# A change to a kernel

A Trainium2 kernel in raw Bass. Each change is traced through the code before it is run; then its result is given, and at the end why.

## The inputs

From the reference program:

~~~python
kernel_name = 'mk_flamingo_gated_d1_seqx_r4_8be621'
~~~

The reference program's inputs, by name, type and shape:

~~~text
x: float32 [16, 128, 512]
ctx_1024: float32 [16, 128, 256]
fside_BxSx2_0: float32 [16, 128, 2]
g_xattn: float32 [1]
g_ffn: float32 [1]
L0_xattn_Wq: float32 [512, 512]
L0_xattn_Wkv: float32 [256, 1024]
L0_xattn_Wout: float32 [512, 512]
L0_xattn_bout: float32 [512]
L0_ffn_gate_w: float32 [16, 512]
L0_ffn_w1: float32 [16, 704, 512]
L0_ffn_w2: float32 [16, 512, 352]
L0_ffn_shared_w1: float32 [1408, 512]
L0_ffn_shared_w2: float32 [512, 704]
~~~

## The kernel

This version passes the check below. Parts that the changes do not touch are left out, as marked.

~~~python
from contextlib import ExitStack
import concourse.bass as bass
from concourse import mybir
F32 = mybir.dt.float32
F32R = mybir.dt.float32r
I32 = mybir.dt.int32
U32 = mybir.dt.uint32
ALU = mybir.AluOpType
ACT = mybir.ActivationFunctionType
AX = mybir.AxisListType
P = 128
BATCHES = 16
D = 512
DC = D // P
CTX = 256
CC = CTX // P
HEADS = 32
HD = D // HEADS
ANG = 8
GROUPS = 8
TOKENS = BATCHES * P
EXPERTS = 16
TOPK = 6
WIDTH = 352
WC = [(0, 128), (128, 128), (256, 96)]
SHARED = 2
BLOCK = 128
SLOTS = 2
CAP = TOKENS + BLOCK
ROWS = EXPERTS * CAP + 2 * BLOCK
BLOCKS = TOKENS * TOPK // BLOCK + EXPERTS - 1
TILES = BLOCKS + BATCHES
STEPS = BLOCKS + SHARED * BATCHES
ROW_W = D
ROW = D + EXPERTS
T_EXPERT, T_ROW, T_W1, T_W2, T_N = 0, 1, 2, 3, 4
EPS = 1e-5
SCALE = HD ** -0.5
TWO_PI = 6.283185307179586
TWO_PI_HI = 6.28125
NEWTON = 3
RSQRT_BITS = 1597463007.0
ROUND = 12582912.0
C_ID, C_UP, C_ONE = 0, 128, 256
C_IOTA = 384
C_CAP = C_IOTA + 16
C_THR = C_CAP + 16
C_TRI = C_THR + 16
C_TURN = C_TRI + 256
C_EVEN = C_TURN + 16
C_ODD = C_EVEN + 1
C_P = C_ODD + 1
C_DUMP = C_P + 1
C_FREQ = C_DUMP + 1
C_N = C_FREQ + 8
def constants():
# ... lines 57 to 71 left out
    c[:, C_FREQ:C_FREQ + 8] = np.tile(np.float32(10000.0) ** (-np.arange(4, dtype=np.float32) / 4), 2)
    return c
def need(eng, sem, value):
    if isinstance(value, int) and value <= 0:
        return
    eng.wait_ge(sem, value)
def waits_apart(eng, passed, *waits):
    for sem, v in waits:
        need(eng, sem, v)
    if any(not isinstance(v, int) for _, v in waits):
        eng.sem_inc(passed, 1)
class Chain:
    def __init__(self, eng, sem, per, block):
        self.eng, self.sem, self.per, self.base, self.k = eng, sem, per, block * per, 0
    def step(self, instruction):
        self.k += 1
        instruction.then_inc(self.sem, 1)
    def sync(self, passed=None, *others):
        if passed:
            waits_apart(self.eng, passed, (self.sem, self.base + self.k), *others)
        else:
            need(self.eng, self.sem, self.base + self.k)
    def end(self):
        assert self.k == self.per, (self.k, self.per)
def rounds(eng, blocks, depth, peeled, one_round):
    def place(r, k):
        return (r - k, (r - k) % 2, (r - k) // 2)
    for r in list(range(peeled)):
        one_round(lambda k: place(r, k) if 0 <= r - k < blocks else None)
    with eng.Fori(peeled // 2, blocks // 2) as i:
        for r in range(2):
            one_round(lambda k: (2 * i + (r - k), (r - k) % 2, i + (r - k) // 2))
    for r in range(blocks, blocks + depth - 1):
        one_round(lambda k: place(r, k) if 0 <= r - k < blocks else None)
def build(nc, x, ctx_t, pos, wq, wkv, wout, bout, gates, gate_w, w1, w2, cf, out):
    rows = nc.dram_tensor("expert_rows", (ROWS, ROW), F32, kind="Internal").ap()
    y_rows = nc.dram_tensor("y_rows", (BLOCKS * BLOCK, D), F32, kind="Internal").ap()
    x1_rows = nc.dram_tensor("x1_rows", (BATCHES, P, D), F32, kind="Internal").ap()
    x2_rows = nc.dram_tensor("x2_rows", (BATCHES, P, D), F32, kind="Internal").ap()
    table_dram = nc.dram_tensor("block_table", (BLOCKS, T_N), I32, kind="Internal").ap()
    with ExitStack() as whole:
        def sb(stack, name, shape, dt=F32):
            return stack.enter_context(nc.sbuf_tensor(name, shape, dt))
        def twice(stack, raw_name, lo_name, shape):
            with nc.sbuf_tensor(raw_name, shape, F32) as raw:
                pass
            return raw, sb(stack, lo_name, shape, F32R)
        def sem(name):
            return whole.enter_context(nc.semaphore(name))
        bank = [whole.enter_context(nc.psum_tensor(f"bank{i}", [P, 512], F32)) for i in range(8)]
# ... lines 122 to 139 left out
        def load_w(eng, e):
            eng.dma_start(w1_raw[:], w1[e]).then_inc(w1_in, 16)
            eng.dma_start(w2_raw[:, 0:2, :], w2[e, 0:2].rearrange("c p n -> p c n")).then_inc(w2_in, 16)
            eng.dma_start(w2_raw[0:96, 2, :], w2[e, 2, 0:96]).then_inc(w2_in, 16)
        def split_w1(pool, e):
            s = slice(e % SLOTS * WIDTH, (e % SLOTS + 1) * WIDTH)
            halves = [slice(0, WIDTH), slice(WIDTH, 2 * WIDTH)]
            pool.wait_ge(w1_in, 16 * (e + 1))
            for d in range(DC):
                for half in range(2):
                    nc.gpsimd.tensor_copy(w1_hi[d][half][:, s], w1_raw[:, d, halves[half]]).then_inc(w_hi_made, 1)
            for d in range(DC):
                pool.wait_ge(w_hi_made, 11 * e + 2 * d + 2)
                for half in range(2):
                    nc.gpsimd.tensor_tensor(w1_lo[d][half][:, s], w1_raw[:, d, halves[half]],
                                            w1_hi[d][half][:, s].bitcast(F32), ALU.subtract).then_inc(w1_made, 1)
        def split_w2(pool, e):
            s = slice(e % SLOTS * D, (e % SLOTS + 1) * D)
            pool.wait_ge(w2_in, 32 * (e + 1))
            for c, (_, m) in enumerate(WC):
                nc.gpsimd.tensor_copy(w2_hi[c][0:m, s], w2_raw[0:m, c, :]).then_inc(w_hi_made, 1)
            pool.wait_ge(w_hi_made, 11 * (e + 1))
            for c, (_, m) in enumerate(WC):
                nc.gpsimd.tensor_tensor(w2_lo[c][0:m, s], w2_raw[0:m, c, :], w2_hi[c][0:m, s].bitcast(F32),
                                        ALU.subtract).then_inc(w2_made, 1)
        def load_after_split(pool, e):
            pool.wait_ge(w1_made, 8 * e)
            pool.wait_ge(w2_made, 3 * e)
            load_w(nc.gpsimd, e)
# ... lines 169 to 174 left out
def phase_a(nc, sb, sem, bank, const, ident, table, table_dram, table_p, table_in, ends_i, pad_at, pads_out,
            slots_all, y_step, tanh2, scattered, load_w, split_w1, split_w2, load_after_split, twice,
            x, ctx_t, pos, wq, wkv, wout, bout, gates, gate_w, cf, rows, x1_rows, x2_rows):
    with ExitStack() as st:
        def t(name, shape, dt=F32):
            return sb(st, name, shape, dt)
        def two(name, shape, dt=F32):
            return [sb(st, f"{name}{j}", shape, dt) for j in range(2)]
        w_hi = t("w_hi", [P, 6144], F32R)
        w_raw, w_lo = twice(st, "w_raw", "w_lo", [P, 6144])
# ... lines 185 to 208 left out
        q_rope, k_rope = q_cos, k_cos
        v_one = two("v_one", [P, HEADS, HD + 1])
        q_t = two("q_t", [P, DC, P])
        k_t = two("k_t", [P, DC, 2, P])
        smax = two("smax", [P, 4])
        soft = two("soft", [P, 4, P])
        ang, turn = (w[:].rearrange("p a b -> p (a b)")[:, 0:2 * BATCHES * ANG]
                     .rearrange("p (t b a) -> p t b a", t=2, b=BATCHES) for w in soft)
        soft_t = two("soft_t", [P, 4, P])
        rsum = t("rsum", [P, HEADS])
        attn = t("attn", [P, HEADS, HD])
        ot0, at_hi = twice(st, "ot0", "at_hi", [P, DC, P])
        ot1, at_lo = twice(st, "ot1", "at_lo", [P, DC, P])
        ot = (ot0, ot1)
        proj = attn[:].rearrange("p h d -> p (h d)")
        x1 = t("x1", [P, D])
        stats2 = t("stats2", [P, 6])
        mean2 = t("mean2", [P, 2])
        rstd2 = t("rstd2", [P, 1])
        row = two("row", [P, ROW])
# ... lines 229 to 236 left out
        cnt, nblk, ends, past, past_end = (t(n, [P, EXPERTS]) for n in ("cnt", "nblk", "ends", "past", "past_end"))
        over, ends3 = (w[:].rearrange("p a b -> p (a b)")[:, 0:256].rearrange("p (a b) -> p a b", a=EXPERTS) for w in soft)
        tb = t("tb", [P, 8])
        pad_zeros = v_one[0][:].rearrange("p h d -> p (h d)")[:, 0:ROW]
# ... lines 241 to 255 left out
        v_done, qt_mm, qt_done, kt_mm, kt_done = (sem(n) for n in ("v_done", "qt_mm", "qt_done", "kt_mm", "kt_done"))
        score_mm, shifted, exp_done, prob_mm, prob_done, pv_mm = (
            sem(n) for n in ("score_mm", "shifted", "exp_done", "prob_mm", "prob_done", "pv_mm"))
        attn_done, at_mm, at_hi_done, at_lo_done, o_mm, x1_done = (
            sem(n) for n in ("attn_done", "at_mm", "at_hi_done", "at_lo_done", "o_mm", "x1_done"))
        x1_out = sem("x1_out")
        var2, rstd2_done, row_done, x2_mm, x2_hi_done, x2_lo_done, gate_mm = (
            sem(n) for n in ("var2", "rstd2_done", "row_done", "x2_mm", "x2_hi_done", "x2_lo_done", "gate_mm"))
        gneg_done, gexp_done, mask_done, rank_mm, slot_done, wrow_done = (
            sem(n) for n in ("gneg_done", "gexp_done", "mask_done", "rank_mm", "slot_done", "wrow_done"))
        slots_kept = sem("slots_kept")
        chain_tail, chain_gate, chain_place, rope_q_chain, rope_k_chain = (
            sem(n) for n in ("chain_tail", "chain_gate", "chain_place", "rope_q_chain", "rope_k_chain"))
        stats1_done, smax_done = sem("stats1_done"), sem("smax_done")
        res_in, seen_done = sem("res_in"), sem("seen_done")
        count_mm, table_chain, table_done, table_out, pad_init, pads_done = (
            sem(n) for n in ("count_mm", "table_chain", "table_done", "table_out", "pad_init", "pads_done"))
        x2_out = [sem(f"x2_out{j}") for j in range(2)]
        gate_cols, rank_cols = bank[1][:, 0:2 * EXPERTS], bank[1][:, 2 * EXPERTS:3 * EXPERTS]
        neg_half, vpos, newt = t("neg_half", [P, 1]), t("vpos", [P, 1]), t("newt", [P, 1])
        newton1, newton2 = sem("newton1"), sem("newton2")
        passed_v, passed_p, passed_sp = sem("passed_v"), sem("passed_p"), sem("passed_sp")
        ot_done, half_read = [sem(f"ot_done{k}") for k in range(2)], sem("half_read")
        ot_mm, psum_zeros = sem("ot_mm"), sem("psum_zeros")
        TAIL_STEPS, GATE_STEPS = 6, 9
        block = st.enter_context(nc.Block(no_gpsimd_drain=True))
        LOAD, PROJECT, ATTEND, TAIL, PLACE = range(5)
        DEPTH, PEELED = 5, 6
        def earlier(at, u, back):
            return (at(ATTEND), u - back) if u >= back else (at(TAIL), u - back + GROUPS)
        @block.sync
        def _(sp):
            sp.dma_start(x_sb[0][:], x[0]).then_inc(x_in[0], 16)
            sp.dma_start(w_raw[:, 0:2048], wq).then_inc(w_in["q"], 16)
            sp.dma_start(const[:], cf).then_inc(small_in, 16)
            sp.dma_start(pos_in[:], pos).then_inc(small_in, 16)
            sp.dma_start(gate2[:], gates).then_inc(small_in, 16)
            sp.dma_start(bout_b[:], bout).then_inc(small_in, 16)
            sp.dma_start(gate_raw[:], gate_w).then_inc(small_in, 16)
            def first_pads(experts):
                for e in experts:
                    first = sp.value_load(pad_at[0:1, e:e + 1], min_val=e * CAP, max_val=e * CAP + TOKENS)
                    sp.dma_start(rows[bass.ds(first, P), :], pad_zeros).then_inc(pads_out[0], 16)
            def one_round(at):
                if at(LOAD):
                    b, j, n = at(LOAD)
                    waits_apart(sp, passed_sp, (xn_done, b - 1))
                    waits_apart(sp, passed_sp, (c_lo_done, b))
                    if not (isinstance(b, int) and b == 0):
# ... lines 305 to 334 left out
        def _(pool):
# ... lines 336 to 341 left out
            def pairs(out_t, cos, sin, chain, done, b):
                o = out_t[:].rearrange("p (a c) -> p a c", c=2)
                c = cos[:].rearrange("p (a c) -> p a c", c=2)
                s = sin[:].rearrange("p (a c) -> p a c", c=2)
                g.tensor_tensor(o[:, :, 0], c[:, :, 0], s[:, :, 1], ALU.subtract).then_inc(chain, 1)
                need(pool, chain, b + 1)
                g.tensor_tensor(o[:, :, 1], s[:, :, 0], c[:, :, 1], ALU.add).then_inc(done, 1)
            def rsqrt(stat, y, chain_sem, done, b):
                ch = Chain(pool, chain_sem, 2 + 3 * NEWTON, b)
                ch.step(g.tensor_scalar(neg_half[:], stat[:, 1:2], EPS, -0.5, ALU.add, ALU.mult))
                ch.sync(passed_p)
                ch.step(g.tensor_scalar(vpos[:], neg_half[:], -2.0, None, ALU.mult))
                ch.sync(passed_p)
                ch.step(g.tensor_scalar(y[:].bitcast(I32), vpos[:].bitcast(I32), -0.5, RSQRT_BITS, ALU.mult, ALU.add))
                ch.sync()
                for k in range(NEWTON):
                    ch.step(g.tensor_tensor(newt[:], y[:], y[:], ALU.mult))
                    ch.sync(passed_p)
                    ch.step(g.tensor_scalar(newt[:], newt[:], neg_half[:, 0:1], 1.5, ALU.mult, ALU.add))
                    ch.sync()
                    last = g.tensor_tensor(y[:], y[:], newt[:], ALU.mult)
                    if k < NEWTON - 1:
                        ch.step(last)
                        ch.sync()
                    else:
                        last.then_inc(done, 1)
                ch.end()
            def scatter(b, j, n):
                waits_apart(pool, passed_p, (slot_done, b + 1), (wrow_done, b + 1))
                for k in range(TOPK):
                    g.indirect_dma_start(rows, bass.IndirectOffsetOnAxis(slots[j][:, k:k + 1], 0), row[j][:], None)\
                        .then_inc(scattered[j], 16)
            def early_weights(r):
                if r == 0:
                    pool.wait_ge(w_hi_done, 1)
                    load_w(nc.gpsimd, 0)
                if r in (2, 4):
                    split_w1(pool, r // 4)
                if r in (3, 5):
                    split_w2(pool, r // 4)
                    load_after_split(pool, r // 4 + 1)
            def one_round(at):
# ... lines 384 to 399 left out
                if at(PLACE):
                    if isinstance(at(PLACE)[0], int) and at(PLACE)[0] == BATCHES - 1:
                        pool.wait_ge(pv_mm, GROUPS * BATCHES)
                        g.memset(pad_zeros, 0.0).then_inc(pad_init, 1)
                    scatter(*at(PLACE))
# ... lines 405 to 407 left out
        @block.scalar
        def _(act):
            a = nc.scalar
            act.wait_ge(small_in, 16 * 5)
            a.activation(tanh2[:], gate2[:], ACT.Tanh).then_inc(tanh_done, 1)
            def split_weights(name):
                lo, hi = parts[name]
                act.wait_ge(w_in[name], 16)
                a.activation(w_hi[:, lo:hi], w_raw[:, lo:hi], ACT.Copy).then_inc(w_hi_done, 1)
            def first_work(u):
                if u == 0:
                    act.wait_ge(angles, 7)
                    a.activation(sincos[:], turn[:], ACT.Sin).then_inc(sincos_done, 1)
                    split_weights("kv")
                if u == 1:
                    split_weights("o")
                    a.activation(gate_hi, gate_raw[:], ACT.Copy).then_inc(w_hi_done, 1)
            def attend(at, u):
                if at(ATTEND):
                    b = at(ATTEND)[0]
                    act.wait_ge(shifted, b * GROUPS + u + 1)
                    a.activation(soft[u % 2][:], soft[u % 2][:], ACT.Exp, scale=SCALE).then_inc(exp_done, 1)
                of, v = earlier(at, u, 1)
                if of:
                    b = of[0]
                    act.wait_ge(prob_mm, b * GROUPS + v + 1)
                    need(act, pv_mm, b * GROUPS + v - 1)
                    a.activation(soft_t[v % 2][:].rearrange("p c n -> p (c n)"), bank[4 + v % 2][:], ACT.Copy)\
                        .then_inc(prob_done, 1)
            def one_round(at):
                for u in range(GROUPS):
                    if at(PROJECT) and u == 0:
                        b = at(PROJECT)[0]
                        act.wait_ge(xt_mm, b + 1)
                        need(act, q_mm, b)
                        a.activation(xt_hi[:].rearrange("p c n -> p (c n)"), bank[0][:], ACT.Copy)\
                            .then_inc(xt_hi_done, 1)
                    if at(TAIL) and u == 3:
                        b = at(TAIL)[0]
                        act.wait_ge(at_mm, b + 1)
                        need(act, o_mm, b)
                        a.activation(at_hi[:].rearrange("p c n -> p (c n)"), bank[1][:], ACT.Copy)\
                            .then_inc(at_hi_done, 1)
                    if at(PROJECT) and u == 5:
                        b, j, n = at(PROJECT)
                        act.wait_ge(qt_mm, b + 1)
                        need(act, score_mm, (b - 1) * GROUPS)
                        a.activation(q_t[j][:].rearrange("p c n -> p (c n)"), bank[0][:], ACT.Copy)\
                            .then_inc(qt_done, 1)
                    if at(PROJECT) and u == 7:
                        b, j, n = at(PROJECT)
                        act.wait_ge(v_mm, b + 1)
                        need(act, pv_mm, (b - 1) * GROUPS)
                        act.wait_ge(ones_done, 2)
                        a.activation(v_one[j][:, :, 0:HD], bank[0][:].rearrange("p (h d) -> p h d", h=HEADS),
                                     ACT.Copy).then_inc(v_done, 1)
                    attend(at, u)
                    if at(PROJECT) and u == 5:
                        b, j, n = at(PROJECT)
                        act.wait_ge(kt_mm, b + 1)
                        need(act, score_mm, (b - 1) * GROUPS)
                        k4 = bank[0][:].rearrange("p (c n) -> p c n", c=DC)
                        a.activation(k_t[j][:, :, 0, :], k4, ACT.Copy, scale=const[:, C_EVEN:C_EVEN + 1])\
                            .then_inc(kt_done, 1)
                        a.activation(k_t[j][:, :, 1, :], k4, ACT.Copy, scale=const[:, C_ODD:C_ODD + 1])\
                            .then_inc(kt_done, 1)
                    if at(ATTEND) and u == 5:
                        b = at(ATTEND)[0]
                        act.wait_ge(pv_mm, b * GROUPS + 4)
                        need(act, o_mm, b)
                        a.activation(ot[0][:].rearrange("p c n -> p (c n)"), bank[6][:], ACT.Copy)\
                            .then_inc(ot_done[0], 1)
                    if at(TAIL) and u == 1:
                        b = at(TAIL)[0]
                        act.wait_ge(pv_mm, (b + 1) * GROUPS)
                        need(act, o_mm, b)
                        a.activation(ot[1][:].rearrange("p c n -> p (c n)"), bank[7][:], ACT.Copy)\
# ... lines 485 to 501 left out
                    if at(PLACE) and u == 2:
                        b = at(PLACE)[0]
                        act.wait_ge(gneg_done, b + 1)
                        a.activation(gexp[:], logits[:], ACT.Exp, bias=gneg[:, 0:1],
                                     accum_out=gsum[:, 0:1]).then_inc(gexp_done, 1)
            rounds(act, BATCHES, DEPTH, PEELED, one_round)
        @block.tensor
        def _(pe):
            def three(dst, lhs, rhs, chunks, lhs_at, rhs_at):
                n = 0
                for c in range(chunks):
                    for l, r in ((0, 0), (0, 1), (1, 0)):
                        last = nc.tensor.matmul(dst, lhs_at(lhs[l], c), rhs_at(rhs[r], c),
                                                start=(n == 0), stop=(n == 3 * chunks - 1))
                        n += 1
                return last
            def four_transposes(dst, src):
                for c in range(DC):
                    last = nc.tensor.transpose(dst[:, c * P:(c + 1) * P], src[:, c * P:(c + 1) * P], ident)
                return last
            xt, ct, at_parts, x2 = (xt_hi, xt_lo), (c_hi, c_lo), (at_hi, at_lo), (x2_hi, x2_lo)
            pe.wait_ge(small_in, 16 * 5)
            pe.wait_ge(ones_done, 2)
            def scores(at, u):
                if at(ATTEND):
                    b, j, n = at(ATTEND)
                    if u == 0:
                        pe.wait_ge(qt_done, b + 1)
                        pe.wait_ge(kt_done, 2 * (b + 1))
                    r = 32 * (u % 4)
                    need(pe, shifted, b * GROUPS + u - 1)
                    for c in range(2):
                        ch = 2 * (u // 4) + c
                        last = nc.tensor.matmul(bank[2 + u % 2][:, c * 2 * P:(c + 1) * 2 * P],
                                                q_t[j][r:r + 32, ch, :],
                                                k_t[j][r:r + 32, ch].rearrange("p e n -> p (e n)"),
                                                start=True, stop=True)
                    last.then_inc(score_mm, 1)
            def probs(at, u):
                of, v = earlier(at, u, 1)
                if of:
                    b = of[0]
                    pe.wait_ge(exp_done, b * GROUPS + v + 1)
                    need(pe, prob_done, b * GROUPS + v - 1)
                    for h in range(4):
                        last = nc.tensor.transpose(bank[4 + v % 2][:, h * P:(h + 1) * P], soft[v % 2][:, h, :], ident)
                    last.then_inc(prob_mm, 1)
            def values(at, u):
                of, v = earlier(at, u, 2)
                if of:
                    b, j, n = of
                    pe.wait_ge(prob_done, b * GROUPS + v + 1)
                    if v == 0:
                        need(pe, half_read, b)
                        if isinstance(b, int) and b == 0:
                            pe.wait_ge(psum_zeros, 2)
                    if v == 4:
                        need(pe, attn_done, b)
                    for i in range(4):
                        h = (2 * (v // 4) + i // 2) * 8 + (v % 4) * 2 + i % 2
                        last = nc.tensor.matmul(bank[6 + v // 4][32 * i:32 * i + HD + 1, (v % 4) * P:(v % 4 + 1) * P],
                                                v_one[j][:, h, :], soft_t[v % 2][:, i, :], start=True, stop=True)
                    last.then_inc(pv_mm, 1)
            def project(u, b, j, n):
                if u == 0:
                    pe.wait_ge(xn_done, b + 1)
                    need(pe, v_done, b)
                    four_transposes(bank[0], xn).then_inc(xt_mm, 1)
                if u == 1:
                    if isinstance(b, int) and b == 0:
                        pe.wait_ge(w_lo_done, 1)
                    pe.wait_ge(xt_lo_done, b + 1)
                    three(bank[0][:], xt, q_w, DC, lambda t, c: t[:, c, :], lambda w, c: w[:, c, :]).then_inc(q_mm, 1)
                if u == 2:
                    if isinstance(b, int) and b == 0:
                        pe.wait_ge(w_lo_done, 2)
                    pe.wait_ge(c_lo_done, b + 1)
                    pe.wait_ge(q_rot, 2 * (b + 1))
                    three(bank[0][:], ct, kv_w, CC, lambda t, c: t[:, c, :], lambda w, c: w[:, c, 0:D])\
                        .then_inc(k_mm, 1)
                if u == 4:
# ... lines 583 to 585 left out
            def project_late(u, b, j, n):
                if u == 5:
                    pe.wait_ge(k_rope_done, b + 1)
                    pe.wait_ge(qt_done, b + 1)
                    four_transposes(bank[0], k_rope).then_inc(kt_mm, 1)
                if u == 7:
                    pe.wait_ge(kt_done, 2 * (b + 1))
                    three(bank[0][:], ct, kv_w, CC, lambda t, c: t[:, c, :], lambda w, c: w[:, c, D:2 * D])\
                        .then_inc(v_mm, 1)
            def tail(u, b, j, n):
                if u in (0, 2):
                    pe.wait_ge(ot_done[u // 2], b + 1)
                    four_transposes(bank[6 + u // 2], ot[u // 2][:].rearrange("p c n -> p (c n)")).then_inc(ot_mm, 1)
            def transpose_values(b, j, n):
                pe.wait_ge(attn_done, b + 1)
                need(pe, x2_lo_done, b)
                need(pe, gexp_done, b)
                four_transposes(bank[1], attn[:].rearrange("p h d -> p (h d)")).then_inc(at_mm, 1)
            def project_out(b, j, n):
                if isinstance(b, int) and b == 0:
                    pe.wait_ge(w_lo_done, 3)
                pe.wait_ge(at_lo_done, b + 1)
                three(bank[1][:], at_parts, o_w, DC, lambda t, c: t[:, c, :], lambda w, c: w[:, c, :])\
                    .then_inc(o_mm, 1)
            def transpose_row(b, j, n):
                pe.wait_ge(row_done, b + 1)
                need(pe, seen_done, b)
                four_transposes(bank[1], row[j]).then_inc(x2_mm, 1)
            def gate_logits(b, j, n):
                pe.wait_ge(x2_lo_done, b + 1)
                if isinstance(b, int) and b == 0:
                    pe.wait_ge(w_lo_done, 4)
                for c in range(DC):
                    nc.tensor.matmul(gate_cols, x2_hi[:, c, :], gate_both[:, c, :], start=(c == 0), stop=False)
                    last = nc.tensor.matmul(gate_cols[:, 0:EXPERTS], x2_lo[:, c, :], gate_hi[:, c, :],
                                            start=False, stop=(c == DC - 1))
                last.then_inc(gate_mm, 1)
            def rank(b):
                pe.wait_ge(mask_done, b + 1)
                need(pe, seen_done, b)
                need(pe, slot_done, b)
                nc.tensor.matmul(rank_cols, const[:, C_UP:C_UP + P], mask[:], start=True, stop=False)
                nc.tensor.matmul(rank_cols, const[:, C_ONE:C_ONE + P], seen[:], start=False, stop=True)\
                    .then_inc(rank_mm, 1)
            def count():
                pe.wait_ge(seen_done, BATCHES)
                nc.tensor.matmul(rank_cols, const[:, C_ONE:C_ONE + P], seen[:], start=True, stop=True)\
                    .then_inc(count_mm, 1)
            def one_round(at):
                for u in range(GROUPS):
                    if at(TAIL) and u == 3:
                        transpose_values(*at(TAIL))
# ... lines 638 to 666 left out
        def _(dve):
            v = nc.vector
            def first_angles():
                dve.wait_ge(small_in, 16 * 5)
                for p in range(2):
                    o = ang[:, 0, :, 4 * p:4 * p + 4]
                    v.tensor_tensor(o, pos_in[:, :, p:p + 1].to_broadcast([P, BATCHES, 4]),
                                    const[:, None, C_FREQ:C_FREQ + 4].to_broadcast([P, BATCHES, 4]), ALU.mult)\
                        .then_inc(angles, 1)
                dve.wait_ge(angles, 2)
# ... lines 677 to 687 left out
            def split_weights(n, name):
                lo, hi = parts[name]
                dve.wait_ge(w_hi_done, n + 1)
                v.tensor_tensor(w_lo[:, lo:hi], w_raw[:, lo:hi], w_hi[:, lo:hi].bitcast(F32), ALU.subtract)\
                    .then_inc(w_lo_done, 1)
            def first_work(at, u):
# ... lines 694 to 706 left out
                if at(PROJECT) and at(PROJECT)[0] == 1:
                    if u == 2:
                        split_weights(2, "o")
                        dve.wait_ge(w_hi_done, 4)
                        v.tensor_tensor(gate_lo, gate_raw[:], gate_hi.bitcast(F32), ALU.subtract)\
                            .then_inc(w_lo_done, 1)
            def rotate(src, cos_o, sin_o, b, done):
                s4 = src.rearrange("p (h a c) -> p h a c", h=HEADS, c=2)
                for k, dst in ((1, cos_o), (0, sin_o)):
                    one = sincos[:, k, bass.ds(b, 1), :].rearrange("p o a -> p (o a)")
                    last = v.tensor_tensor(dst[:].rearrange("p (h a c) -> p h a c", h=HEADS, c=2), s4,
                                           one[:, None, :, None].to_broadcast([P, HEADS, ANG, 2]), ALU.mult)
                    last.then_inc(done, 1)
            def load(u, b, j, n):
# ... lines 721 to 732 left out
                    need(dve, xt_mm, b)
                    v.tensor_scalar(xn[:], x_sb[j][:], mean1[:, 0:1], rstd1[:, 0:1], ALU.subtract, ALU.mult)\
                        .then_inc(xn_done, 1)
            def project(u, b, j, n):
                if u == 0:
                    dve.wait_ge(xt_hi_done, b + 1)
                    need(dve, q_mm, b)
                    v.tensor_tensor(xt_lo[:].rearrange("p c n -> p (c n)"), bank[0][:],
                                    xt_hi[:].rearrange("p c n -> p (c n)").bitcast(F32), ALU.subtract)\
                        .then_inc(xt_lo_done, 1)
                if u == 1:
                    dve.wait_ge(q_mm, b + 1)
                    need(dve, qt_mm, b)
                    rotate(bank[0][:], q_cos, q_sin, b, q_rot)
                if u == 2:
                    dve.wait_ge(k_mm, b + 1)
                    need(dve, kt_mm, b)
                    rotate(bank[0][:], k_cos, k_sin, b, k_rot)
            def attend(u, b, j, n):
                dve.wait_ge(score_mm, b * GROUPS + u + 1)
                s3 = bank[2 + u % 2][:].rearrange("p (h n) -> p h n", h=4)
                v.tensor_reduce(smax[u % 2][:], s3, AX.X, ALU.max).then_inc(smax_done, 1)
                dve.wait_ge(smax_done, b * GROUPS + u + 1)
                need(dve, prob_mm, b * GROUPS + u - 1)
                v.tensor_tensor(soft[u % 2][:], s3, smax[u % 2][:, :, None].to_broadcast([P, 4, P]), ALU.subtract)\
                    .then_inc(shifted, 1)
            def normalised_row(b, j, n):
                dve.wait_ge(var2, b + 1)
                dve.wait_ge(rstd2_done, b + 1)
                need(dve, scattered[j], 16 * TOPK * n)
                need(dve, x2_out[j], 16 * n)
                v.tensor_scalar(row[j][:, 0:D], x1[:], mean2[:, 0:1], rstd2[:, 0:1], ALU.subtract, ALU.mult)\
                    .then_inc(row_done, 1)
            def tail(u, b, j, n, ch):
                if u in (0, 2):
                    k = u // 2
                    dve.wait_ge(ot_mm, 2 * b + k + 1)
                    sums = bank[6 + k][:].rearrange("p (g e) -> p g e", e=32)[:, :, HD]
                    ch.step(v.reciprocal(rsum[:, 16 * k:16 * k + 16], sums))
                    ch.sync()
                    need(dve, at_mm, b)
                    for c in range(2):
                        src, scale = (w.rearrange("p (v a c e) -> p v a c e", v=4, a=2, c=2)[:, :, c]
                                      for w in (bank[6 + k][:], rsum[:, 16 * k:16 * k + 16]))
                        last = v.tensor_tensor(
                            attn[:, 16 * k + 8 * c:16 * k + 8 * c + 8, :].rearrange("p (v c) d -> p v c d", v=4),
                            src[:, :, :, 0:HD], scale.to_broadcast([P, 4, 2, HD]), ALU.mult)
                        if c == 0:
                            ch.step(last)
                        else:
                            last.then_inc(attn_done if k else half_read, 1)
                if u == 3:
                    dve.wait_ge(at_hi_done, b + 1)
                    need(dve, o_mm, b)
                    v.tensor_tensor(at_lo[:].rearrange("p c n -> p (c n)"), bank[1][:],
                                    at_hi[:].rearrange("p c n -> p (c n)").bitcast(F32), ALU.subtract)\
                        .then_inc(at_lo_done, 1)
                if u == 4:
                    dve.wait_ge(o_mm, b + 1)
                    ch.step(v.tensor_tensor(proj, bank[1][:], bout_b[:], ALU.add))
            def residual(b, j, n, ch):
                ch.sync()
                dve.wait_ge(res_in, 16 * (b + 1))
                need(dve, x1_out, 16 * b)
                v.scalar_tensor_tensor(out=x1[:], in0=proj, scalar=tanh2[:, 0:1], in1=x_res[:],
                                       op0=ALU.mult, op1=ALU.add).then_inc(x1_done, 1)
                dve.wait_ge(x1_done, b + 1)
                ch.step(v.bn_stats(stats2[:], x1[:]))
                ch.sync(passed_v)
                v.bn_aggr(mean2[:], stats2[:]).then_inc(var2, 1)
                ch.end()
            def gate(u, b, j, n, ch):
# ... lines 805 to 809 left out
                if u == 1:
                    dve.wait_ge(gate_mm, b + 1)
                    ch.step(v.tensor_copy(logits[:], gate_cols[:, EXPERTS:2 * EXPERTS]))
                    ch.sync()
                    ch.step(v.tensor_tensor(logits[:], gate_cols[:, 0:EXPERTS], logits[:], ALU.add))
                    ch.sync()
                    ch.step(v.tensor_reduce(gmax[:], logits[:], AX.X, ALU.max))
                    ch.sync()
                    v.tensor_scalar(gneg[:], gmax[:], -1.0, None, ALU.mult).then_inc(gneg_done, 1)
                if u == 5:
                    dve.wait_ge(gexp_done, b + 1)
                    ch.step(v.reciprocal(grec[:], gsum[:]))
                    ch.sync()
                    ch.step(v.tensor_scalar(prob[:], gexp[:], grec[:, 0:1], None, ALU.mult))
                    ch.sync(passed_v)
                    ch.step(v.max(top[:], prob[:]))
                    ch.sync(passed_v)
                    ch.step(v.max_index(top_i[:], top[:], prob[:]))
                    ch.sync()
                    ch.step(v.tensor_copy(top_f[:], top_i[:]))
                    ch.sync()
                    ch.step(v.tensor_tensor(pick[:],
                                            const[:, None, C_IOTA:C_IOTA + EXPERTS].to_broadcast([P, TOPK, EXPERTS]),
                                            top_f[:, 0:TOPK, None].to_broadcast([P, TOPK, EXPERTS]), ALU.is_equal))
                    ch.sync()
                    v.tensor_reduce(mask[:], pick[:].rearrange("p k e -> p e k"), AX.X, ALU.add).then_inc(mask_done, 1)
# ... lines 836 to 839 left out
            def place(b, j, n):
                ch = Chain(dve, chain_place, 3, b)
                dve.wait_ge(rank_mm, b + 1)
                ch.step(v.tensor_tensor(slot_e[:], rank_cols, const[:, C_CAP:C_CAP + EXPERTS],
                                        ALU.add))
                v.tensor_tensor(seen[:], seen[:], mask[:], ALU.add).then_inc(seen_done, 1)
                ch.sync()
                ch.step(v.tensor_tensor(pick_slot[:], pick[:], slot_e[:, None, :].to_broadcast([P, TOPK, EXPERTS]),
                                        ALU.mult))
                ch.sync()
                ch.step(v.tensor_reduce(slot_f[:, 0:TOPK], pick_slot[:], AX.X, ALU.add))
                ch.sync()
                need(dve, scattered[j], 16 * TOPK * n)
# ... lines 853 to 855 left out
            def block_table():
                last = [0]
                def link(ins):
                    last[0] += 1
                    ins.then_inc(table_chain, 1)
                    dve.wait_ge(table_chain, last[0])
                dve.wait_ge(count_mm, 1)
                link(v.tensor_copy(cnt[:], rank_cols))
                v.tensor_tensor(pad_at[:], cnt[:], const[:, C_CAP:C_CAP + EXPERTS], ALU.add).then_inc(pads_done, 1)
                link(v.tensor_tensor(over, cnt[:, :, None].to_broadcast([P, EXPERTS, 16]),
                                     const[:, None, C_THR:C_THR + 16].to_broadcast([P, EXPERTS, 16]), ALU.is_gt))
                link(v.tensor_reduce(nblk[:], over, AX.X, ALU.add))
                link(v.tensor_scalar(nblk[:], nblk[:], 1.0, None, ALU.max))
                link(v.tensor_scalar(y_step[:], nblk[:], float(BLOCK), float(-CAP), ALU.mult, ALU.add))
                link(v.tensor_tensor(ends3, nblk[:, None, :].to_broadcast([P, EXPERTS, EXPERTS]),
                                     const[:, C_TRI:C_TRI + 256].rearrange("p (a c) -> p a c", a=EXPERTS), ALU.mult))
                link(v.tensor_reduce(ends[:], ends3, AX.X, ALU.add))
# ... lines 873 to 893 left out
            def one_round(at):
                ch = Chain(dve, chain_tail, TAIL_STEPS, at(TAIL)[0]) if at(TAIL) else None
                gate_ch = Chain(dve, chain_gate, GATE_STEPS, at(PLACE)[0]) if at(PLACE) else None
                for u in range(GROUPS):
                    if at(TAIL) and u in (3, 4):
                        tail(u, *at(TAIL), ch)
# ... lines 900 to 922 left out
def phase_b(nc, sb, sem, bank, const, ident, table, table_in, ends_i, pad_at, pads_out, slots_all, y_step, tanh2,
            scattered, split_w1, split_w2, load_after_split, w1_hi, w1_lo, w2_hi, w2_lo, w1_made, w2_made, h_mm, y_mm,
            rows, y_rows, x1_rows, x2_rows, out):
    with ExitStack() as st:
        def two(name, shape, dt=F32):
            return [sb(st, f"{name}{j}", shape, dt) for j in range(2)]
        xr = two("xr", [P, ROW])
        pad_row = sb(st, "pad_row", [P, ROW])
# ... lines 931 to 953 left out
        LOOP_FROM, LOOP_TO = 4, (BLOCKS - 4) // 2 * 2
        def steps(eng, one_step):
            def static(i):
                return lambda d: (i + d, (i + d) % 2, (i + d) // 2)
            def looped(k, r):
                return lambda d: (2 * k + (r + d), (r + d) % 2, k + (r + d) // 2)
            for i in range(0, LOOP_FROM):
                one_step(i, static(i))
            with eng.Fori(LOOP_FROM // 2, LOOP_TO // 2) as k:
                for r in range(2):
                    one_step(None, looped(k, r))
            for i in range(LOOP_TO, STEPS + 2):
                one_step(i, static(i))
        finish_at = {min(BLOCKS + SHARED * (b + 1) + (5 - b // 4), STEPS + 1): b
                     for b in range(BATCHES)}
        def tile_of(i):
            return i if i < BLOCKS else BLOCKS + (i - BLOCKS) // SHARED
        def starts_tile(i, d):
            return i is None or (0 <= i + d < STEPS and (i + d < BLOCKS or (i + d - BLOCKS) % SHARED == 0))
        def ends_tile(i, d):
            return i is None or (0 <= i + d < STEPS and (i + d < BLOCKS or (i + d - BLOCKS) % SHARED == SHARED - 1))
        def live(i, d):
            return i is None or 0 <= i + d < STEPS
        def routed(i, d):
            return i is None or i + d < BLOCKS
        def tile(i, at, d):
            if i is None or i + d < BLOCKS:
                return at(d)
            t = tile_of(i + d)
            return t, t % 2, t // 2
        @block.sync
        def _(sp):
            def pads(experts):
                for e in experts:
                    first = sp.value_load(pad_at[0:1, e:e + 1], min_val=e * CAP, max_val=e * CAP + TOKENS)
                    sp.dma_start(rows[bass.ds(first, P), :], pad_row[:]).then_inc(pads_out[e // 4], 16)
            def first_row(g):
                return sp.value_load(table[0:1, bass.ds(g * T_N + T_ROW, 1)], min_val=0, max_val=ROWS - BLOCK)
            def load(t, j, n):
                if isinstance(t, int) and t >= BLOCKS:
                    sp.wait_ge(x_mm, t - 1)
                    sp.dma_start(xr[j][:, 0:D], x2_rows[t - BLOCKS]).then_inc(x_in[j], 16)
                    return
                first = first_row(t)
                waits_apart(sp, passed, (x_mm, t - 1), (meta_done, t - 1))
                sp.dma_start(xr[j][:], rows[bass.ds(first, P), :]).then_inc(x_in[j], 16)
            def store(t, j, n):
                waits_apart(sp, passed, (y_done, t + 1))
                sp.dma_start(y_blocks[t], y[j][:]).then_inc(y_out[j], 16)
            def load_x1(b):
                need(sp, comb_done, b - 1)
                sp.dma_start(x1_t[b % 2][:], x1_rows[b]).then_inc(x1_in[b % 2], 16)
# ... lines 1006 to 1049 left out
            def find_rows_of_y():
                for n, e in enumerate(range(EXPERTS - 1, 0, -1)):
                    need(pool, slot_chain, 2 * n)
                    nc.gpsimd.tensor_scalar(past[:], slots_all[:], float(e * CAP), y_step[:, e - 1:e],
                                            ALU.is_ge, ALU.mult).then_inc(slot_chain, 1)
                    pool.wait_ge(slot_chain, 2 * n + 1)
                    nc.gpsimd.tensor_tensor(slots_all[:], slots_all[:], past[:], ALU.add).then_inc(slot_chain, 1)
                pool.wait_ge(slot_chain, 2 * (EXPERTS - 1))
                nc.gpsimd.tensor_copy(y_slots[:], slots_all[:]).then_inc(slot_chain, 1)
# ... lines 1059 to 1081 left out
            def y_out_of_psum(t, j, n):
                act_e.wait_ge(y_mm, t + 1)
                need(act_e, y_out[j], 16 * n)
                a.activation(y[j][:], y_bank[:], ACT.Copy).then_inc(y_done, 1)
            def x_high(t, j, n, before):
                act_e.wait_ge(x_mm, t + 1)
                need(act_e, h_mm, before)
                a.activation(x_hi[j][:].rearrange("p c n -> p (c n)"), x_bank[:], ACT.Copy).then_inc(x_hi_done, 1)
            def a_high(g, j, n):
                act_e.wait_ge(a_mm, g + 1)
                need(act_e, y_mm, g - 1)
                a.activation(a_hi[j][:].rearrange("p c n -> p (c n)"), a_bank[:, 0:3 * P], ACT.Copy)\
                    .then_inc(a_hi_done, 1)
            def gate(g, j, n):
                act_e.wait_ge(h_mm, g + 1)
                need(act_e, act_done, g - 1)
                a.activation(silu[j][:], g_bank[:, 0:WIDTH], ACT.Silu).then_inc(silu_done, 1)
# ... lines 1099 to 1117 left out
            def transpose_x(t, j, n):
                pe.wait_ge(x_in[j], 16 * (n + 1))
                need(pe, x_lo_done, t)
                for c in range(DC):
                    last = nc.tensor.transpose(x_bank[:, c * P:(c + 1) * P], xr[j][:, c * P:(c + 1) * P], ident)
                last.then_inc(x_mm, 1)
            w1_reg, w2_reg = pe.alloc_register("w1_columns"), pe.alloc_register("w2_columns")
            def next_w1(i, at):
                if live(i, 0) and routed(i, 0):
                    pe.reg_load(w1_reg, table[0:1, bass.ds(at(0)[0] * T_N + T_W1, 1)])
            def next_w2(i, at):
                if live(i, -1) and routed(i, -1):
                    pe.reg_load(w2_reg, table[0:1, bass.ds(at(-1)[0] * T_N + T_W2, 1)])
# ... lines 1131 to 1151 left out
            def transpose_act(g, j, n):
                pe.wait_ge(act_done, g + 1)
                need(pe, a_lo_done, g)
                for c in range(3):
                    last = nc.tensor.transpose(a_bank[:, c * P:(c + 1) * P], act[j][:, c * P:(c + 1) * P], ident)
                last.then_inc(a_mm, 1)
# ... lines 1158 to 1201 left out
            def meta(t, j, n):
                e = dve.value_load(table[0:1, bass.ds(t * T_N + T_EXPERT, 1)], min_val=0, max_val=EXPERTS - 1)
                waits_apart(dve, passed_dve, (act_done, t - 1), (w1_made, 8 * (e + 1)))
                dve.wait_ge(x_in[j], 16 * (n + 1))
                v.tensor_copy(row_w[j][:], xr[j][:, bass.ds(e + ROW_W, 1)]).then_inc(meta_done, 1)
            def x_low(t, j, n):
                dve.wait_ge(x_hi_done, t + 1)
                v.tensor_tensor(x_lo[j][:].rearrange("p c n -> p (c n)"), x_bank[:],
                                x_hi[j][:].rearrange("p c n -> p (c n)").bitcast(F32), ALU.subtract)\
                    .then_inc(x_lo_done, 1)
            def a_low(g, j, n):
                dve.wait_ge(a_hi_done, g + 1)
                v.tensor_tensor(a_lo[j][:].rearrange("p c n -> p (c n)"), a_bank[:, 0:3 * P],
                                a_hi[j][:].rearrange("p c n -> p (c n)").bitcast(F32), ALU.subtract)\
                    .then_inc(a_lo_done, 1)
            def gated(i, at):
                g, j, n = at(0)
                scale = row_w[j][:, 0:1] if routed(i, 0) else tanh2[:, 1:2]
                if routed(i, 0):
                    e = dve.value_load(table[0:1, bass.ds(g * T_N + T_EXPERT, 1)], min_val=0, max_val=EXPERTS - 1)
                    waits_apart(dve, passed_dve, (w2_made, 3 * (e + 1)), (meta_done, g + 1))
                dve.wait_ge(silu_done, g + 1)
                need(dve, a_mm, g - 1)
                v.scalar_tensor_tensor(out=act[j][:, 0:WIDTH], in0=silu[j][:], scalar=scale, in1=u_bank[:, 0:WIDTH],
                                       op0=ALU.mult, op1=ALU.mult).then_inc(act_done, 1)
            def combine_rows(b):
                j = b % 2
                dve.wait_ge(gathered[j], 16 * TOPK * (b // 2 + 1))
                need(dve, comb_done, b)
                v.tensor_tensor(tree[:], gath[j][:, 0:3, :], gath[j][:, 3:6, :], ALU.add).then_inc(tree_chain, 1)
            def combine(b):
                j, links = b % 2, 3 * b
                dve.wait_ge(x1_in[j], 16 * (b // 2 + 1))
                dve.wait_ge(tree_chain, links + 1)
                v.tensor_tensor(tree[:, 0, :], tree[:, 0, :], tree[:, 1, :], ALU.add).then_inc(tree_chain, 1)
                v.tensor_tensor(tree[:, 2, :], tree[:, 2, :], x1_t[j][:], ALU.add).then_inc(tree_chain, 1)
                dve.wait_ge(tree_chain, links + 3)
                v.tensor_tensor(comb[j][:], tree[:, 0, :], tree[:, 2, :], ALU.add).then_inc(comb_done, 1)
            def finish(b):
                j = b % 2
                dve.wait_ge(y_mm, BLOCKS + SHARED * (b + 1))
                dve.wait_ge(comb_done, b + 1)
                need(dve, o_out[j], 16 * (b // 2))
                v.tensor_tensor(o_t[j][:], y_banks[b % 3][:], comb[j][:], ALU.add).then_inc(y_done, 1)
# ... lines 1246 to 1266 left out
def kernel(**inputs):
# ... lines 1268 to 1270 left out
    def arr(name):
        return np.asarray(inputs[name])
    def chunks(w):
        return np.ascontiguousarray(w.reshape(w.shape[0] // P, P, w.shape[1]).transpose(1, 0, 2))
# ... lines 1275 to 1298 left out
    args = [nc.dram_tensor(f"in_{n}", a.shape, mybir.dt.from_np(a.dtype), kind="ExternalInput").ap()
            for n, a in arrays.items()]
    out = nc.dram_tensor("out", (BATCHES, P, D), F32, kind="ExternalOutput").ap()
# ... lines 1302 to 1305 left out
~~~

## The check

Each version is built for the chip and then run in the instruction-level simulator with its race detector on. The run must end, and the outputs must be finite and agree with the reference within bounds. A version can fail by a data race, a semaphore race, a deadlock, NaN or inf, wrong values, a read of memory that it has not written, or a refusal by the build. The simulator fills memory that was never written with NaN and refuses most reads of bytes that still belong to an earlier tile.

## Change 1, to the kernel above

~~~diff
--- before.py
+++ after.py
@@ -277,7 +277,7 @@
         passed_v, passed_p, passed_sp = sem("passed_v"), sem("passed_p"), sem("passed_sp")
         ot_done, half_read = [sem(f"ot_done{k}") for k in range(2)], sem("half_read")
         ot_mm, psum_zeros = sem("ot_mm"), sem("psum_zeros")
-        TAIL_STEPS, GATE_STEPS = 6, 9
+        TAIL_STEPS, GATE_STEPS = 4, 9
         block = st.enter_context(nc.Block(no_gpsimd_drain=True))
         LOAD, PROJECT, ATTEND, TAIL, PLACE = range(5)
         DEPTH, PEELED = 5, 6
@@ -528,10 +528,9 @@
                     if u == 0:
                         pe.wait_ge(qt_done, b + 1)
                         pe.wait_ge(kt_done, 2 * (b + 1))
-                    r = 32 * (u % 4)
                     need(pe, shifted, b * GROUPS + u - 1)
                     for c in range(2):
-                        ch = 2 * (u // 4) + c
+                        ch, r = u // 2, 64 * (u % 2) + 32 * c
                         last = nc.tensor.matmul(bank[2 + u % 2][:, c * 2 * P:(c + 1) * 2 * P],
                                                 q_t[j][r:r + 32, ch, :],
                                                 k_t[j][r:r + 32, ch].rearrange("p e n -> p (e n)"),
@@ -558,7 +557,7 @@
                     if v == 4:
                         need(pe, attn_done, b)
                     for i in range(4):
-                        h = (2 * (v // 4) + i // 2) * 8 + (v % 4) * 2 + i % 2
+                        h = 4 * v + i
                         last = nc.tensor.matmul(bank[6 + v // 4][32 * i:32 * i + HD + 1, (v % 4) * P:(v % 4 + 1) * P],
                                                 v_one[j][:, h, :], soft_t[v % 2][:, i, :], start=True, stop=True)
                     last.then_inc(pv_mm, 1)
@@ -771,16 +770,10 @@
                     ch.step(v.reciprocal(rsum[:, 16 * k:16 * k + 16], sums))
                     ch.sync()
                     need(dve, at_mm, b)
-                    for c in range(2):
-                        src, scale = (w.rearrange("p (v a c e) -> p v a c e", v=4, a=2, c=2)[:, :, c]
-                                      for w in (bank[6 + k][:], rsum[:, 16 * k:16 * k + 16]))
-                        last = v.tensor_tensor(
-                            attn[:, 16 * k + 8 * c:16 * k + 8 * c + 8, :].rearrange("p (v c) d -> p v c d", v=4),
-                            src[:, :, :, 0:HD], scale.to_broadcast([P, 4, 2, HD]), ALU.mult)
-                        if c == 0:
-                            ch.step(last)
-                        else:
-                            last.then_inc(attn_done if k else half_read, 1)
+                    v.tensor_tensor(attn[:, 16 * k:16 * k + 16, :],
+                                    bank[6 + k][:].rearrange("p (g e) -> p g e", e=32)[:, :, 0:HD],
+                                    rsum[:, 16 * k:16 * k + 16, None].to_broadcast([P, 16, HD]), ALU.mult)\
+                        .then_inc(attn_done if k else half_read, 1)
                 if u == 3:
                     dve.wait_ge(at_hi_done, b + 1)
                     need(dve, o_mm, b)
~~~

### Trace

1. The hunks, in order.
 - Constants: `TAIL_STEPS` goes from 6 to 4. It is the per-batch length of the Chain on semaphore `chain_tail`.
 - `scores`: the line `r = 32 * (u % 4)` goes, and `ch, r = u // 2, 64 * (u % 2) + 32 * c` comes inside the c loop. It touches slices of `q_t[j]` and `k_t[j]`, with output in banks 2 and 3.
 - `values`: `h` becomes `4 * v + i`. It touches the head index into `v_one[j]`, with output in banks 6 and 7.
 - `tail`, u in (0, 2): two `tensor_tensor` instructions per half become one. It touches banks 6 and 7, `rsum`, `attn`, `half_read`, `attn_done` and one `ch.step` per half.

2. `TAIL_STEPS`. `Chain.end` asserts `self.k == self.per`.
 - Old steps per batch: reciprocal at k=0 and k=1 (2), the c=0 multiply at both (2), the `proj` add at u==4 (1) and `bn_stats` (1), so 6.
 - New steps: 2 + 0 + 1 + 1 = 4.
 - The base is `block * per`, so batch 0 covers 0..4, batch 7 covers 28..32 and batch 15 covers 60..64. Each batch makes exactly four increments, so the waits meet the right values. The count holds.

3. Do the head indices agree?
 - One partition slice of 32 holds two heads of HD = 16, and `k_t[:, :, 0]` and `[:, :, 1]` are the copies scaled by `C_EVEN` and `C_ODD`. A score matmul at (ch, r) therefore gives heads 8·ch + r/16 + e, in column block 2c+e of the bank.
 - New, u=0: ch=0, r=0 then 32, heads 0,1 then 2,3.
 - New, u=3: ch=1, r=64 then 96, heads 12,13 then 14,15.
 - New, u=7: ch=3, r=64 then 96, heads 28,29 then 30,31.
 - That is 4u + i with i = 2c + e. `values` uses `h = 4 * v + i`, giving 0..3, 12..15 and 28..31 for the same u. All 32 heads are covered once.

4. Does the output land in the right place in `attn`?
 - `values` writes head 4v+i to partitions 32i.. and columns (v%4)·128 of bank 6 + v//4. After the ACT copy into `ot` and `four_transposes`, column group g = 4·(v%4)+i holds it, with the 17 useful entries first.
 - The new multiply sends group g of half k to `attn[:, 16k+g, :]`. For v=5, i=2: k=1, g=6, slot 22, and 4·5+2 = 22.
 - The denominator read `[:, :, HD]` puts group g in `rsum[:, 16k+g]`, the same index the multiply reads. The values are consistent.

5. Legality of the new multiply: output `[P,16,16]` in SBUF, in0 `[P,16,16]` from one PSUM bank with steps 32 and 1, in1 `rsum[..., None]` broadcast to the same shape from SBUF. There is one PSUM tensor input, within the limit for VectorE, and fp32 throughout.

6. Which waits left with the removed block?
 - None was a wait; only two chain increments went. `need(dve, at_mm, b)` and `ch.sync()` remain before the multiply, and `ch.sync()` orders the reciprocal before the read of `rsum`.
 - `half_read` still fires once at k=0, after the only read of bank 6, and PE waits on it at v == 0 of the next batch. `attn_done` fires at k=1 and guards bank 7 and the transpose of `attn`.
 - Could the k=0 write of `attn` be unseen when `attn_done` is met? It precedes the k=1 multiply on VectorE's strict FIFO queue, and PE reaches `transpose_values` only after that later instruction finishes. Nothing fails there.

7. Back to `scores`, for the write side. The guard is `need(pe, shifted, b * GROUPS + u - 1)`, placed once before the c loop, and only `last.then_inc(score_mm, 1)` follows it. Between the two matmuls of one u there is no wait.
 - Old u=0: both matmuls have r=0, so row tile 0, into bank 2 columns 0..255 and 256..511.
 - Old u=1: both have r=32, into bank 3.
 - Old u=2: both have r=64, into bank 2, after `shifted` reached b·8+1, hence after u=0's scores had been read out.
 - So before the change, matmuls of different row tiles in one bank were always separated by that wait.

8. New, b=0, u=0: c=0 reads `q_t[0][0:32, 0, :]` (row tile at 0) and writes bank 2, partitions 0..127, columns 0..255. Then c=1 reads `q_t[0][32:64, 0, :]` (row tile at 32) and writes bank 2, partitions 0..127, columns 256..511.
 - u=1: rows 64 and 96, both into bank 3. A middle trip, b=7, u=4: rows 0 and 32 of chunk 2 into bank 2. Last, b=15, u=7: rows 64 and 96 of chunk 3 into bank 3.
 - K is 32, so each matmul occupies one 32-row strip, and the two strips differ in every pair.

9. Are these two writes ordered, being on one engine and one queue? The Trainium skill's TensorE page says that matmuls on different row groups run concurrently in the array, starting about 4 ns apart. Ordered start and completion do not separate their streams of 256 columns.
 - The skill's PSUM page states that different row tiles may not access the same bank at the same time and that software must synchronise them. Two unordered TensorE writes from different row tiles of one tiling mode into one bank × quadrant raise the collision error at 4 or more columns per matmul. Here there are 256 columns over all four quadrants.
 - Do the disjoint columns save it? The collision is by bank × quadrant, not by address, so they do not. Nothing printed stands between the c=0 and c=1 matmuls, so the two writes conflict.

10. Do other matmuls now share the fault? `values` uses all 128 rows of `soft_t`, and its four outputs at 32i are column tiles on disjoint partitions, which the same page allows. The accumulate bits in `scores` are harmless by themselves: each matmul has `start=True` and does not accumulate into the other's columns. Between u and u+2 the `shifted` wait still separates uses of one bank.

11. Weighing. Arithmetic, counts, shapes and semaphores all close, and left to queue order the values would be right. The remaining fault is the pair of unsynchronised writes to one PSUM bank from different row tiles, present in every score group from b=0, u=0. It does not hang or disturb the build by any printed check. The forecast is a PSUM bank conflict, reported at the first score pair. The doubt is whether the detector models two writes of TensorE itself.

Verdict before the run: it fails with a data race (chance of passing: 13 in 100).

### Result

The version failed with a data race.

~~~text
PsumBankConflict: PSUM bank conflict (core 0): PE WRITE(bank2) and the earlier PE WRITE(bank2) both use PSUM bank 2, partitions 0-31, and nothing orders them: the earlier instruction is PE instruction #37 and engine PE is only synchronized with PE instructions through #30. PSUM collision: two Tensor Engine matmuls from different row tiles (stationary operands at SBUF partitions 0 and 32, tiling mode 32x128) write the same PSUM bank quadrant (partitions 0-127 and 0-127) without ordering. The PE array runs different row tiles of one tiling mode concurrently; on trn2 this is NRT error 1004 (PSUM_COLLISION) at 4 or more fp32 columns per matmul and silently wrong sums at 1-2 columns.
Prior Instruction I-1815 :  PE Matmult wait:S[kt_done]>=2 out=[dt.float32@bank2_set:[[512, 128], [1, 256]]] in=[dt.float32@k_t0_set:[[1024, 32], [1, 256]], dt.float32@q_t0_set:[[512, 32], [1, 128]]] start_tensor_calc=True stop_tensor_calc=True tile_size=(32, 128) tile_position=(0, 0) 
Current Instruction I-1816 :  PE Matmult out=[dt.float32@bank2_set+256:[[512, 128], [1, 256]]] in=[dt.float32@k_t0_set+32768:[[1024, 32], [1, 256]], dt.float32@q_t0_set+16384:[[512, 32], [1, 128]]] start_tensor_calc=True stop_tensor_calc=True tile_size=(32, 128) tile_position=(32, 0)  update:S[score_mm]++1
~~~

## Trying a fix

Steps 7 to 9 found this: I-1815 (row tile 0, columns 0..255) and I-1816 (row tile 32, columns 256..511) both write bank 2, unordered. Consecutive heads force two row tiles per bank, so the first matmul's completion must be waited for before the second; this keeps `h = 4 * v + i`.

~~~diff
--- before.py
+++ after.py
@@ -278,4 +278,5 @@
         ot_done, half_read = [sem(f"ot_done{k}") for k in range(2)], sem("half_read")
         ot_mm, psum_zeros = sem("ot_mm"), sem("psum_zeros")
+        score_half = sem("score_half")
         TAIL_STEPS, GATE_STEPS = 4, 9
         block = st.enter_context(nc.Block(no_gpsimd_drain=True))
@@ -532,4 +533,7 @@
                     for c in range(2):
                         ch, r = u // 2, 64 * (u % 2) + 32 * c
+                        if c == 1:
+                            last.then_inc(score_half, 1)
+                            pe.wait_ge(score_half, b * GROUPS + u + 1)
                         last = nc.tensor.matmul(bank[2 + u % 2][:, c * 2 * P:(c + 1) * 2 * P],
                                                 q_t[j][r:r + 32, ch, :],
~~~

Each group adds one increment of `score_half` before its wait for `b * GROUPS + u + 1`, from 1 up to 128, so the second row tile starts only after the first has completed, and no cycle arises. `shifted` still orders the next use of the bank. The new risks are one more semaphore against an unprinted total and one more computed wait in the loop. The head order and the four chain steps already agree, so a pass is likely. Chance of passing: 88 in 100.

The patched version passed the check.

The pass confirms that waiting for the first matmul of a pair closes the conflict, and that the new head order, the single multiply and the four chain steps give right values; the patched version was not run on a chip. The patch cures the fault, and gives up any overlap of the pair's two row tiles. Another place to mend is the row choice, one `r` for both matmuls, which would need a head order such as the former one.

## Why change 1 failed

The deciding rule is stated by the message and by the Trainium skill's PSUM page: different row tiles may not write one bank at once, and software must order them. Before the change, `r = 32 * (u % 4)` outside the loop gave both matmuls of one u the same row tile, and the `shifted` wait separated successive uses of a bank. The message gives NRT error 1004, `PSUM_COLLISION`, at four or more columns on trn2.

The trace in hindsight. The forecast was right, for the real cause, and steps 7 to 9 decided it. One statement in step 6 is false: the multiply at k=0 is not "the only read of bank 6", since the reciprocal reads its denominators there and the ScalarE copy into `ot[0]` reads the bank before the transposes. The multiply is the last read, and `ch.sync()` puts it after the reciprocal, so what step 6 concludes about `half_read` stands. The doubt in step 11, whether two TensorE writes are checked against each other, is settled: they are. The failing run stopped at the first score pair; the patched version ran to the end, which bears out the values and the order of heads argued in steps 3 and 4 and the chain count of step 2.

To carry over. When a change reorders which rows of the stationary operand feed successive matmuls into one PSUM bank, check that no two matmuls from different row tiles of one tiling mode write the same quadrant of it without a wait for the earlier one's completion or an explicit drain between them; disjoint columns and a shared queue do not order them.
